# A change to a kernel

A Trainium2 kernel in raw Bass. Each change is traced through the code before it is run; then its result is given, and at the end why.

## The inputs

From the reference program:

~~~python
kernel_name = 'mk_adj_resnorm_d4_adj_256_a24c0c'
~~~

The reference program's inputs, by name, type and shape:

~~~text
x: float32 [4096, 256]
adj: int32 [4096, 4096]
L0_gnn_W: float32 [4, 256, 64]
L0_gnn_a: float32 [4, 128, 1]
L1_gnn_W: float32 [256, 256]
L1_gnn_a1: float32 [64]
L1_gnn_a2: float32 [64]
L2_gnn_W: float32 [256, 256]
L2_gnn_a_src: float32 [256, 1]
L2_gnn_a_dst: float32 [256, 1]
L2_gnn_W_bcdt: float32 [256, 384]
L2_gnn_b_bcdt: float32 [384]
L2_gnn_abp_w: float32 [128, 256]
L2_gnn_abp_b: float32 [256]
L2_gnn_cp_w: float32 [128, 1]
L2_gnn_cp_b: float32 [1]
L2_gnn_W_hz: float32 [256, 1024]
L2_gnn_b_hz: float32 [1024]
L2_gnn_out_w: float32 [512, 256]
L2_gnn_out_b: float32 [256]
L2_gnn_fe1_w: float32 [256, 512]
L2_gnn_fe1_b: float32 [512]
L2_gnn_fe_ln_g: float32 [512]
L2_gnn_fe_ln_b: float32 [512]
L2_gnn_fe2_w: float32 [512, 256]
L2_gnn_fe2_b: float32 [256]
L2_gnn_A: float32 [128]
L2_gnn_D: float32 [1]
L2_gnn_g1_w: float32 [512, 512]
L2_gnn_g1_b: float32 [512]
L2_gnn_g_ln_g: float32 [512]
L2_gnn_g_ln_b: float32 [512]
L2_gnn_g2_w: float32 [512, 256]
L2_gnn_g2_b: float32 [256]
L2_gnn_ln_g: float32 [256]
L2_gnn_ln_b: float32 [256]
L3_gnn_W: float32 [256, 256]
L3_gnn_b: float32 [256]
L3_gnn_a: float32 [256, 1]
~~~

## The kernel

This version passes the check below. Parts that the changes do not touch are left out, as marked.

~~~python
from contextlib import ExitStack
import concourse.bass as bass
from concourse import mybir
ds = bass.ds
ALU = mybir.AluOpType
ACT = mybir.ActivationFunctionType
AX = mybir.AxisListType
RMAX = bass.bass_isa.ReduceOp.max
F32 = mybir.dt.float32
BF16 = mybir.dt.bfloat16
FP8 = mybir.dt.float8e4
U8 = mybir.dt.uint8
U32 = mybir.dt.uint32
I32 = mybir.dt.int32
P = 128
N = 4096
F = 256
T = N // P
QT = 4
QUADS = T // QT
H = 4
# ... lines 22 to 24 left out
KW = PARTS * C
GT = 4
GI = GT * P
NG = N // GI
BITS = 8
Q = T // BITS
WORDS = GI // 4
ONE = 0x40404040
BIG = 2.0 ** 60
SLOPES = (0.01, 0.2, 0.2)
EPS = 1e-5
CHUNK = 8
# ... lines 37 to 43 stand in the diff
EI = ET * P
EG = T // ET
# ... lines 46 to 51 stand in the diff
def first_values_before(l):
    return sum(2 * FIRST_CHUNKS for m in TURN if m < l)
B2 = 1.0 - SLOPES[2]
# ... lines 55 to 68 left out
class Chain:
    def __init__(self, sem):
        self.sem, self.start, self.local, self.base = sem, 0, 0, 0
    def enter(self, i, per):
        self.base, self.per, self.local = self.start + i * per, per, 0
    def settle(self):
        self.start += self.local
        self.base, self.local = self.start, 0
    def leave(self, trips):
        assert self.local == self.per, (self.local, self.per)
        self.start += trips * self.per
        self.base, self.local = self.start, 0
    def next(self):
        self.local += 1
        return self.base + self.local
def gnn_kernel(nc, A, out, last_layer=3):
    with ExitStack() as ctx:
        def sb(name, shape, dt=F32):
            return ctx.enter_context(nc.sbuf_tensor(name, shape, dt))
        def sem(name):
            return ctx.enter_context(nc.semaphore(name))
        packed = sb("packed", [P, Q, N // 4], U32)
# ... lines 91 to 93 left out
        values = sb("values", [P, 2, T, 2 * KW], BF16)
# ... lines 95 to 101 left out
        arena = sb("arena", [P, T * F])
        weights = sb("weights", [P, 2, F + 2 * H])
        avec = sb("avec", [P, 2, F])
        bvec = sb("bvec", [P, F])
        scores = sb("scores", [P, 2 * H, T])
        kscores = sb("kscores", [P, H, T])
        kpass = sb("kpass", [P, 2, T])
        emul = sb("emul", [P, 2, H, T])
        cmul = sb("cmul", [P, 2, H, T])
        zrow = sb("zrow", [P, 3, H, T])
        smax = sb("smax", [P, 2, H])
        srcT = sb("srcT", [P, P])
# ... lines 114 to 120 stand in the diff
        minus_half, minus_one = exponents[:, 0:1], exponents[:, 1:1 + GT].unsqueeze(2)
        credits = sb("credits", [P, 16])
# ... lines 123 to 129 stand in the diff
        xT = tiles_room[:, 0:QT * F]
        vtmp_dve = tiles_room[:, QT * F:QT * F + CHUNK * 2 * C].rearrange("p (a n c) -> p a n c", a=2, c=C)
        ex = [vroom[:, i * QT * F:(i + 1) * QT * F].rearrange("p (t f) -> p t f", t=QT) for i in range(3)]
# ... lines 133 to 197 left out
        bank = [ctx.enter_context(nc.psum_tensor(f"bank{i}", [P, 512], F32)) for i in range(8)]
        ps_a, ps_b, ps_c, ps_d = (bank[i][:, :] for i in (5, 6, 7, 4))
        ps_o1 = [(ps_b, ps_c), (bank[0][:, :], bank[1][:, :])]
        ps_o3 = [(ps_a, ps_c), (bank[0][:, :], bank[1][:, :])]
        ps_o4 = [ps_a, bank[0][:, :]]
        ps_3T, ps_3h = [bank[2][:, :], bank[3][:, :]], [ps_d, ps_b]
        src_dram = [nc.dram_tensor(f"src_dram{l}", [H * T, P], F32)[:, :] for l in range(3)]
# ... lines 205 to 214 stand in the diff
        s_elulow = sem("elu_low")
        s_eluadd = sem("elu_added")
        s_eluexp = sem("elu_exp")
# ... lines 218 to 223 left out
        s_h = sem("h_made")
# ... lines 225 to 227 left out
        s_src = sem("src_transposed")
# ... lines 229 to 236 left out
        s_vals = sem("values_made")
        s_srow = [sem("srow_loaded0"), sem("srow_loaded1")]
        s_above = sem("above_made")
        s_sides = sem("sides_made")
        s_unit = sem("unit_multiplied")
        s_sums = sem("sums_made")
        s_quot = sem("quotients_made")
        s_out = sem("out_stored")
        s_kpass = sem("pass_scores_made")
        class E:
            pass
        E.weights, E.rows, E.last_row = sem("e_weights_loaded"), sem("e_rows_loaded"), sem("e_ln_b_loaded")
# ... lines 249 to 251 left out
        E.slice, E.bank, E.raw = sem("e_slice_multiplied"), sem("e_bank_done"), sem("e_bank_copied")
# ... lines 253 to 268 left out
        SUMS = NG * H + 1
        @block.sync
        def _(sp):
            def load_vector(dst, src):
                sp.dma_start(dst, src.partition_broadcast(P)).then_inc(s_w, 16)
            def load_weights(l):
                if l == 0:
                    for k in range(2):
                        sp.dma_start(weights[:, k, 0:F].rearrange("p (h d) -> p h d", h=H),
                                     A["L0_gnn_W"][:, k * P:(k + 1) * P, :].rearrange("h p d -> p h d"))\
                            .then_inc(s_w, 16)
                    for s in range(2):
                        for hd in range(H):
                            load_vector(avec[:, s, hd * D:(hd + 1) * D], A["L0_gnn_a"][hd, s * D:(s + 1) * D, 0])
                    return
                sp.dma_start(weights[:, :, 0:F], A[f"L{l}_gnn_W"].rearrange("(k p) f -> p k f", p=P))\
                    .then_inc(s_w, 16)
                if l == 1:
                    for s, name in enumerate(("L1_gnn_a1", "L1_gnn_a2")):
                        for hd in range(H):
                            load_vector(avec[:, s, hd * D:(hd + 1) * D], A[name])
                elif l == 2:
                    load_vector(avec[:, 0, :], A["L2_gnn_a_src"][:, 0])
                    load_vector(avec[:, 1, :], A["L2_gnn_a_dst"][:, 0])
                else:
# ... lines 294 to 300 stand in the diff
                sp.wait_ge(s_src, l + 1)
                sp.dma_start(src_dram[l], srcT[:, :]).then_inc(s_srcst, 16)
                sp.wait_ge(s_srcst, 16 * (l + 1))
                flat = src_dram[l].rearrange("a b -> (a b)")
                def load(slot, grp):
                    sp.dma_start(srow[:, slot, :], flat[ds(grp * GI, GI)].partition_broadcast(P))\
                        .then_inc(s_srow[slot], 16)
                def load_next(gg, slot):
                    sp.wait_ge(s_above, (gg * 2 + (l * H * NG + slot - 1)) * BITS)
                    load(slot, gg * 2 + slot)
                if l == 2:
                    load(0, 0)
                    load(1, 1)
                    for g in range(2, NG):
# ... lines 315 to 330 stand in the diff
            def e_matrices():
                sp.wait_ge(s_packed, T + CREDIT)
                bcdt = A["L2_gnn_W_bcdt"].rearrange("(k p) f -> p k f", p=P)
                sp.dma_start(m_bdtc[:, :, 0:SD], bcdt[:, :, 0:SD]).then_inc(E.weights, 16)
                sp.dma_start(m_bdtc[:, :, SD:2 * SD], bcdt[:, :, 2 * SD:3 * SD]).then_inc(E.weights, 16)
                for name, m in (("fe1_w", m_fe1), ("W_hz", m_hz), ("fe2_w", m_fe2), ("out_w", m_out),
                                ("g1_w", m_g1)):
                    sp.dma_start(m, A[f"L2_gnn_{name}"].rearrange("(k p) f -> p k f", p=P)).then_inc(E.weights, 16)
                sp.dma_start(m_abp, A["L2_gnn_abp_w"]).then_inc(E.weights, 16)
            def e_rows():
                sp.wait_ge(s_unit, (H + H - 1) * UNITS + CREDIT)
                sp.dma_start(m_g2, A["L2_gnn_g2_w"].rearrange("(k p) f -> p k f", p=P)).then_inc(E.weights, 16)
                sp.dma_start(w_c, A["L2_gnn_W_bcdt"].rearrange("(k p) f -> p k f", p=P)[:, :, SD:2 * SD])\
                    .then_inc(E.rows, 16)
                for dst, src in ((row_A, A["L2_gnn_A"]), (row_cp, A["L2_gnn_cp_w"][:, 0]),
# ... lines 346 to 351 left out
                    sp.dma_start(dst, src.partition_broadcast(P)).then_inc(E.rows, 16)
                for name, c in (("abp_b", c_abp), ("b_hz", c_hz), ("fe_ln_g", ln_full[:, 0:4]),
                                ("fe_ln_b", ln_full[:, 4:8]), ("g_ln_g", ln_full[:, 8:12]),
                                ("g_ln_b", ln_full[:, 12:16])):
                    sp.dma_start(c, A[f"L2_gnn_{name}"].rearrange("(c p) -> p c", p=P),
# ... lines 357 to 375 stand in the diff
                    sp.wait_ge(s_exps, 3)
                    sp.dma_start(row["ln_b"], A["L2_gnn_ln_b"].partition_broadcast(P)).then_inc(E.last_row, 16)
                    score_rows(2)
                    sp.wait_ge(E.uT, 4 * EG)
# ... lines 380 to 382 left out
            with sp.Fori(0, QUADS) as q:
                sp.wait_ge(s_xmade, q * QT + (T * NORMS[4] + QT))
                sp.dma_start(out[ds(q * (QT * P), QT * P), :].rearrange("(t p) f -> p t f", p=P),
                             x[:, ds(q * QT, QT), :]).then_inc(s_out, 16)
            sp.wait_ge(s_out, 16 * QUADS)
        loaded_weights = [16 * 10, 16 * 19, 16 * 22, 16 * 25]
        E_WEIGHTS, E_ROWS = 16 * 9, 16 * 20
        def value_parts(eng, chain, vtmp, l, kind, j0, n, p, slot):
            big, rest = vtmp[:, 0, 0:n, :], vtmp[:, 1, 0:n, :]
            factor, hd = (emul[:, kind, p:p + 1], p) if l < 3 else (emul[:, 0, 1:2], 2 * p + kind)
            e = factor[:, :, ds(j0, n)].rearrange("p a n -> p n a")
            part = [values[:, slot, ds(j0, n), kind * KW + i * C:kind * KW + (i + 1) * C] for i in range(PARTS)]
            eng.tensor_copy(big[:, :, D:C], e)
            eng.tensor_tensor(big[:, :, 0:D], h[:, ds(j0, n), hd * D:(hd + 1) * D],
                              e.to_broadcast([P, n, D]), ALU.mult).then_inc(chain.sem, 1)
            eng.wait_ge(chain.sem, chain.next())
            eng.nop(nofuse=True)
            eng.tensor_copy(part[0], big).then_inc(chain.sem, 1)
            eng.wait_ge(chain.sem, chain.next())
            eng.nop(nofuse=True)
            eng.tensor_tensor(rest, big, part[0], ALU.subtract).then_inc(chain.sem, 1)
            eng.wait_ge(chain.sem, chain.next())
            eng.nop(nofuse=True)
            eng.tensor_copy(part[1], rest).then_inc(chain.sem, 1)
            eng.wait_ge(chain.sem, chain.next())
            eng.nop(nofuse=True)
            return eng.tensor_tensor(part[2], rest, part[1], ALU.subtract)
# ... lines 410 to 419 left out
        def _(pool):
            chain = Chain(s_pool)
            pool.memset(exponents[:, 1:1 + GT], -1.0)
            for i, signal in enumerate((s_quot, s_quot)):
                pool.memset(credits[:, 12 + i:13 + i], 0.0).then_inc(signal, 1)
# ... lines 425 to 435 left out
            def make_rstd(l, q, st=lnst):
                pool.wait_ge(s_var, q + (NORMS[l] * QUADS + 1))
                pool.nop(nofuse=True)
                pool.tensor_scalar(st[:, :, 8:9], st[:, :, 7:8], EPS, None, ALU.add).then_inc(s_pool, 1)
                pool.wait_ge(s_pool, chain.next())
                pool.tensor_tensor(st[:, :, 9:10], st[:, :, 8:9],
# ... lines 442 to 456 stand in the diff
                if l < 3:
                    c = [cmul[:, s, p:p + 1, ds(g * GT, GT)].rearrange("p a n -> p n a")
                         .to_broadcast([P, GT, C]) for s in range(2)]
                    pool.tensor_tensor(quot[:, 0], sums[:, par, :, 0, :], c[0], ALU.mult)
                    pool.tensor_tensor(quot[:, 1], sums[:, par, :, 1, :], c[1], ALU.mult)\
                        .then_inc(s_pool, 1)
                    pool.wait_ge(s_pool, chain.next())
                    pool.nop(nofuse=True)
                    pool.tensor_tensor(quot[:, 2], quot[:, 0], quot[:, 1], ALU.add).then_inc(s_pool, 1)
                    pool.wait_ge(s_pool, chain.next())
                    pool.nop(nofuse=True)
                    total, inverse = quot[:, 2], quot[:, 0, :, 0:1]
                    pool.tensor_tensor(inverse, total[:, :, D:C], minus_one, ALU.pow)\
                        .then_inc(s_pool, 1)
                    pool.wait_ge(s_pool, chain.next())
                    pool.nop(nofuse=True)
                    done = pool.tensor_tensor(dst, total[:, :, 0:D], inverse.to_broadcast([P, GT, D]), ALU.mult)
                    done.then_inc(s_quot, 1)
                    return
                total = sums[:, par]
                least, inverse = (quot[:, i, :, 0:2].unsqueeze(3) for i in range(2))
                pool.tensor_scalar(least, total[:, :, :, D:C], 2e-38, None, ALU.max).then_inc(s_pool, 1)
                pool.wait_ge(s_pool, chain.next())
                pool.nop(nofuse=True)
                pool.tensor_tensor(quot[:, 1, :, 0:2], quot[:, 0, :, 0:2], minus_one.to_broadcast([P, GT, 2]), ALU.pow)\
                    .then_inc(s_pool, 1)
                pool.wait_ge(s_pool, chain.next())
# ... lines 484 to 507 stand in the diff
                        for par in range(2):
                            g = gg * 2 + par
# ... lines 510 to 538 left out
            def dense2():
# ... lines 540 to 554 left out
                def parts(j):
# ... lines 556 to 558 left out
                    at, b = (j % 2) * ET, j // (EG - 1)
# ... lines 560 to 614 left out
        def _(act):
            def copy_quad_xT(l, q):
                for half in range(2):
                    act.wait_ge(s_xtps, q * 2 + (l * 2 * QUADS + half + 2))
                    act.activation(xT[:, 2 * half:2 * half + 2].rearrange("p t k n -> p (t k n)"), bank[half][:, :],
                                   ACT.Copy).then_inc(s_xt, 1)
# ... lines 621 to 632 left out
            def stats(l):
                if l < 3:
                    act.wait_ge(s_srcps, l + 1)
                    act.activation(srcT[:, :], bank[4][:, 0:P], ACT.Copy).then_inc(s_src, 1)
# ... lines 637 to 647 left out
            def first_cast(l, u, i):
                for kind, (vtmp, _, _, part) in enumerate(first_tiles(l, u)):
# ... lines 650 to 659 stand in the diff
                        last = act.activation(above[:, k % 2, q, :], srow[:, par, :], ACT.Relu, scale=BIG,
                                              bias=kpass[:, p % 2, k * Q + q:k * Q + q + 1], saturate=False)
# ... lines 662 to 668 stand in the diff
                    for k in range(BITS):
                        above_of(k, range(Q))
                    return
                for k in range(0, BITS, 2):
# ... lines 673 to 684 left out
                        above_of(k + 1, (2, 3))
                    else:
# ... lines 687 to 700 stand in the diff
                for u in range(BITS // 2):
                    for i in range(2):
# ... lines 703 to 861 left out
            for l in range(last_layer + 1):
                if l == 3:
                    dense2()
                if l == 1:
                    for q in range(3):
# ... lines 867 to 875 stand in the diff
                    attention(l)
                elif l == 3:
# ... lines 878 to 884 left out
        def _(pe):
            def dense(l, q):
                for half in range(2):
                    for i in (2 * half, 2 * half + 1):
                        if l > 0:
                            pe.wait_ge(s_xmade, q * QT + (NORMS[l] * T + i + 1))
# ... lines 891 to 894 left out
                pe.wait_ge(s_h, q * QT + (l * T + 1))
                width = F + 2 * H
                for i in range(QT):
                    pe.wait_ge(s_xt, q * 2 + (l * 2 * QUADS + i // 2 + 1))
                    for k in range(2):
# ... lines 900 to 923 stand in the diff
                    pe.wait_ge(s_sides, at * BITS + (TURN[l] * H * UNITS + k + 1 + CREDIT))
                    pe.nop(nofuse=True)
                    for q in range(Q):
                        v = values[:, slot, k * Q + q, :]
                        start, final = (k == 0 and q == 0), (k == BITS - 1 and q == Q - 1)
                        for it in range(GT):
                            acc = bank[GT * par + it]
                            rows = slice(it * P, (it + 1) * P)
                            if l < 3:
                                pe.matmul(acc[:, 0:KW], pos[:, k % 2, q, :].bitcast(FP8)[:, rows], v[:, 0:KW],
                                          start=start, stop=final, skip_group_check=True)
                                last = pe.matmul(acc[:, KW:2 * KW], neg[:, k % 2, q, :].bitcast(FP8)[:, rows],
                                                 v[:, KW:2 * KW], start=False, stop=final, skip_group_check=True)
                            else:
# ... lines 938 to 967 stand in the diff
                def product(dst, lhsT, rhs):
                    for k in range(len(lhsT)):
                        last = pe.matmul(dst, lhsT[k], rhs[k], start=(k == 0), stop=(k == len(lhsT) - 1))
                    return last
                def rows(m, t):
# ... lines 973 to 975 left out
                def across(ps, tiles, made):
# ... lines 977 to 980 left out
                    last.then_inc(made, 1)
# ... lines 982 to 1011 left out
                def comb(j):
                    at, b = (j % 2) * ET, j // (EG - 1)
# ... lines 1014 to 1160 left out
            for i, signal in enumerate((s_unit, s_unit, s_packmm, s_packmm, s_xtps)):
                pe.transpose(bank[i][:, 0:P], ident[:, :], ident[:, :]).then_inc(signal, 1)
            for l in range(last_layer + 1):
                if l == 3:
                    dense2()
                if l < 3:
                    pe.wait_ge(s_wfix, l + 1)
# ... lines 1168 to 1174 stand in the diff
                    attention(l)
            if last_layer == 2:
                dense2()
# ... lines 1178 to 1213 stand in the diff
                if l == 1:
                    dve.wait_ge(s_eluexp, q + 1)
                    dve.scalar_tensor_tensor(out=ex[q % 3], in0=ex[q % 3], scalar=-1.0, in1=hq, op0=ALU.add,
                                             op1=ALU.max).then_inc(s_dve, 1)
                    dve.wait_ge(s_dve, chain.next())
                    dve.tensor_tensor(xq, xq, ex[q % 3], ALU.add).then_inc(s_eluadd, 1)
                    dve.wait_ge(s_eluadd, q + 1)
                else:
                    dve.tensor_tensor(xq, xq, hq, ALU.add).then_inc(s_dve, 1)
# ... lines 1223 to 1322 left out
            def stats(l):
# ... lines 1324 to 1342 left out
                dve.tensor_tensor(z, src, top, ALU.add).then_inc(s_dve, 1)
                dve.wait_ge(s_dve, chain.next())
                dve.tensor_scalar(az, z, SLOPES[l], None, ALU.mult).then_inc(s_dve, 1)
# ... lines 1346 to 1350 left out
                dve.tensor_scalar(kscores[:, :, :], dst, BIG, None, ALU.mult).then_inc(s_shift, 1)
                chain.settle()
                dve.wait_ge(s_exps, l + 1)
            def sum_parts(l, half, slot, it):
                parts = bank[GT * half + it][:, 0:2 * KW].rearrange("p (k a c) -> p k c a", k=2, a=PARTS)
# ... lines 1356 to 1362 stand in the diff
                    last = sum_parts(l, half, slot, it)
                last.then_inc(s_sums, 1)
            LINKS = {0: 2 * BITS, 1: 2 * BITS, 3: 0}
            def output_norm(q, k):
                xq, hq = (m[:, ds(q * QT, QT), :] for m in (x, h))
                if k == 2:
                    dve.wait_ge(s_quot, q + (2 * H * NG + (PASSES[3] - 1) * NG + 1 + CREDIT))
                    dve.tensor_tensor(xq, xq, hq, ALU.add).then_inc(s_dve, 1)
# ... lines 1371 to 1382 left out
                elif k in (6, 7):
                    dve.wait_ge(s_rstd, q + (NORMS[4] * QUADS + 1))
                    for i in (0, 1) if k == 6 else (2, 3):
# ... lines 1386 to 1392 stand in the diff
                    chain.enter(norm, 2)
                for k in range(BITS):
# ... lines 1395 to 1401 stand in the diff
                        first_products(l, k // 2)
                    if l == 3:
                        dve.wait_ge(s_unit, unit - 1 + CREDIT)
                        dve.tensor_scalar(edge[:, r], words, shift[0], ONE, shift[1], ALU.bitwise_and)\
                            .then_inc(s_sides, 1)
# ... lines 1407 to 1410 left out
                    else:
# ... lines 1412 to 1416 left out
                        dve.wait_ge(s_above, unit + 1)
                        dve.wait_ge(s_unit, unit - 1 + CREDIT)
                        dve.tensor_tensor(pos[:, r], edge[:, r], above[:, r].bitcast(U32), ALU.bitwise_and)\
                            .then_inc(s_dve, 1)
                        if first and k % 2 == 0:
# ... lines 1422 to 1440 stand in the diff
                with dve.Fori(first, NG // 2) as gg:
                    for par in range(2):
# ... lines 1443 to 1467 stand in the diff
                        one_pass(l, p)
                    chain.leave(H * NG)
# ... lines 1470 to 1482 left out
            def dense2():
# ... lines 1484 to 1494 left out
                def norm(n, rstd_made, tile, st, signal):
# ... lines 1496 to 1526 left out
                def hs2_of(i):
# ... lines 1528 to 1530 left out
                    made = hs2[:, i % 2]
# ... lines 1532 to 1565 left out
                def tanh_scores(r):
# ... lines 1567 to 1570 left out
                    made = dve.tensor_reduce(scores3[:, 0, r * ET:(r + 1) * ET], low3[r % 2], AX.X, ALU.add)
# ... lines 1572 to 1649 left out
                fused_norm(EG - 3)
                g_in(EG - 2, 0)
# ... lines 1652 to 1658 stand in the diff
                g_in(EG - 1, 0)
                tanh_scores(0)
# ... lines 1661 to 1696 left out
            for i, signal in enumerate((s_sides, s_sides, s_h, s_packed, s_packed)):
                dve.memset(credits[:, 3 + i:4 + i], 0.0).then_inc(signal, 1)
            for it in range(GT):
                dve.memset(bank[it][:, :], 0.0)
                last = dve.memset(bank[GT + it][:, :], 0.0)
            last.then_inc(s_const, 1)
            dve.memset(credits[:, 2:3], 0.0).then_inc(s_sums, 1)
# ... lines 1704 to 1715 stand in the diff
                    stats2()
                else:
                    stats(l)
# ... lines 1719 to 1723 left out
def kernel(**inputs):
# ... lines 1725 to 1730 left out
    for name, a in inputs.items():
        a = _np.ascontiguousarray(a)
        arrays[f"in_{name}_dram"] = a
        args[name] = nc.dram_tensor(f"in_{name}_dram", a.shape, _mybir.dt.from_np(a.dtype),
                                    kind="ExternalInput").ap()
# ... lines 1736 to 1739 left out
~~~

## The check

Each version is built for the chip and then run in the instruction-level simulator with its race detector on. The run must end, and the outputs must be finite and agree with the reference within bounds. A version can fail by a data race, a semaphore race, a deadlock, NaN or inf, wrong values, a read of memory that it has not written, or a refusal by the build. The simulator fills memory that was never written with NaN and refuses most reads of bytes that still belong to an earlier tile.

## Change 1, to the kernel above

~~~diff
--- before.py
+++ after.py
@@ -37,7 +37,6 @@
 FIRST_CHUNKS = T // CHUNK
 UNITS = NG * BITS
 PACKED_FIRST = QUADS
-PACKING = (T - PACKED_FIRST) // GT
 DI = 512
 SD = 128
 ET = 2
@@ -46,6 +45,14 @@
 CREDIT = 2
 NORMS = {1: 0, 2: 1, 4: 2}
 TURN = {0: 0, 1: 1, 3: 2}
+FRONT = [(0, 0), (0, 1), (0, 2), (0, 3), (0, 4), (1, 0), (0, 5), (0, 6), (0, 7), (1, 1)]
+PACKS = 3
+PACKING = (T - PACKED_FIRST) // PACKS
+def packs_of(at):
+    return range(PACKED_FIRST + at * PACKS, PACKED_FIRST + (at + 1) * PACKS) if at < PACKING else ()
+def packed_before(at):
+    return PACKED_FIRST + min(at, PACKING) * PACKS
+assert all(packed_before(at) >= (g + 1) * GT for at, (p, g) in enumerate(FRONT)) and packed_before(PACKING) == T
 PASSES = {0: H, 1: H, 3: H // 2}
 def values_before(l):
     return sum((H - 1) * NG for m in TURN if m < l)
@@ -114,7 +121,7 @@
         sums = sb("sums", [P, 2, GT, 2, C])
         quot = sb("quot", [P, 3, GT, C])
         vtmp_pool = sb("vtmp_pool", [P, 2, CHUNK, C])
-        prod = vtmp_pool[:, 0].rearrange("p n c -> p (n c)")[:, 0:2 * F].rearrange("p (s f) -> p s f", s=2)
+        prod = zrow[:, :, :, :].rearrange("p a h t -> p (a h t)")[:, 0:F]
         lnst2 = sb("lnst", [P, 2, QT, 16])
         lnst = lnst2[:, 0]
         exponents = sb("exponents", [P, 1 + GT])
@@ -123,7 +130,7 @@
         ident = sb("ident", [P, P])
         powers = sb("powers", [P, BITS, P], BF16)
         adj_in = arena[:, 0:4096].bitcast(I32).rearrange("p (s n) -> p s n", s=2)
-        adj_bf = arena[:, 4096:6144].bitcast(BF16).rearrange("p (s n) -> p s n", s=2)
+        adj_bf = arena[:, 4096:8192].bitcast(BF16).rearrange("p (t s n) -> p t s n", t=2, s=2)
         packed_bytes = packed[:, :, :].bitcast(U8)
         vroom = values[:, :, :, :].rearrange("p s t c -> p (s t c)").bitcast(F32)
         tiles_room = vroom[:, T * KW:]
@@ -205,10 +212,12 @@
         s_x = sem("x_loaded")
         s_w = sem("weights_loaded")
         s_wfix = sem("weights_fixed")
+        s_fold = sem("weights_times_a")
         s_adj = [sem("adj_loaded0"), sem("adj_loaded1")]
         s_adjbf = sem("adj_is_bf16")
         s_packmm = sem("pack_matmul")
         s_packed = sem("packed_stored")
+        s_banksum = sem("bank_summed")
         s_const = sem("constants_made")
         s_dve = sem("dve_chain")
         s_pool = sem("pool_chain")
@@ -294,7 +303,8 @@
                     load_vector(bvec[:, :], A["L3_gnn_b"])
             def load_adj(t):
                 for half in range(2):
-                    sp.wait_ge(s_adjbf, t * 2 + (half - 1))
+                    if t > 0:
+                        sp.wait_ge(s_adjbf, t * 2 + (half - 1))
                     sp.dma_start(adj_in[:, half, :], A["adj"][ds(t * P, P), half * 2048:(half + 1) * 2048])\
                         .then_inc(s_adj[half], 16)
             def score_rows(l):
@@ -315,16 +325,19 @@
                         sp.wait_ge(E.relu, (g - 1) * (BITS * Q))
                         load(g % 2, g)
                     return
-                first = 0
+                load(0, 0)
+                load(1, NG * FRONT[1][0] + FRONT[1][1] if l == 0 else 1)
+                first = 1
                 if l == 0:
-                    load(0, 0)
-                    load(1, 1)
-                    with sp.Fori(0, PACKING // 2) as gg:
-                        for slot in range(2):
-                            for i in range(GT):
-                                load_adj(gg * (2 * GT) + (PACKED_FIRST + slot * GT + i))
-                            load_next(gg + 1, slot)
-                    first = 1 + PACKING // 2
+                    for at in range(1, len(FRONT) - 1):
+                        for t in packs_of(at - 1):
+                            if t > PACKED_FIRST:
+                                load_adj(t)
+                        p, g = FRONT[at + 1]
+                        sp.wait_ge(s_above, at * BITS)
+                        load((at + 1) % 2, p * NG + g)
+                    first = len(FRONT) // 2
+                load_weights(l + 1)
                 with sp.Fori(first, H * NG // 2) as gg:
                     for slot in range(2):
                         load_next(gg, slot)
@@ -357,19 +370,16 @@
                                  allow_slow_non_contiguous=True).then_inc(E.rows, 16)
             sp.dma_start(x[:, :, :], A["x"].rearrange("(t p) f -> p t f", p=P)).then_inc(s_x, 16)
             load_weights(0)
-            for half in range(2):
-                sp.dma_start(adj_in[:, half, :], A["adj"][0:P, half * 2048:(half + 1) * 2048])\
-                    .then_inc(s_adj[half], 16)
-            with sp.Fori(1, PACKED_FIRST) as t:
+            for t in range(PACKED_FIRST + 1):
                 load_adj(t)
             for l in range(4):
                 if l == 1:
                     e_matrices()
                 if l < 2:
                     score_rows(l)
-                if l < min(3, last_layer):
-                    sp.wait_ge(s_h, T * (l + 1) + 1)
-                    load_weights(l + 1)
+                if l == 2:
+                    sp.wait_ge(s_h, T * 3 + 1)
+                    load_weights(3)
                 if l == 1:
                     e_rows()
                 if l == 2:
@@ -442,15 +452,15 @@
                                    minus_half.unsqueeze(2).to_broadcast([P, QT, 1]), ALU.pow)\
                     .then_inc(s_rstd, 1)
             def rstd_of_quads(l):
-                for q in range(QUADS):
+                for q in range(1, QUADS):
                     make_rstd(l, q, lnst2[:, q % 2])
                 chain.settle()
             def global_max(l):
                 n = H if l < 2 else 1
                 pool.wait_ge(s_pmax, l + 1)
                 pool.partition_all_reduce(smax[:, 1, 0:n], smax[:, 0, 0:n], P, RMAX).then_inc(s_max, 1)
-            def quotient(l, p, g, par):
-                pool.wait_ge(s_sums, p * NG + g + (TURN[l] * SUMS + 3))
+            def quotient(l, p, g, par, at=None):
+                pool.wait_ge(s_sums, (p * NG + g if at is None else at) + (TURN[l] * SUMS + 3))
                 pool.nop(nofuse=True)
                 width = F // PASSES[l]
                 dst = h[:, ds(g * GT, GT), p * width:(p + 1) * width]
@@ -484,24 +494,46 @@
                 pool.nop(nofuse=True)
                 pool.tensor_tensor(dst.rearrange("p t (k d) -> p t k d", k=2), total[:, :, :, 0:D],
                                    inverse.to_broadcast([P, GT, 2, D]), ALU.mult).then_inc(s_quot, 1)
+            def values_of(l, p, g):
+                for kind in range(2):
+                    made = value_parts(pool, chain, vtmp_pool, l, kind, g * GT, GT, p, p % 2)
+                made.then_inc(s_vals, 1)
+            def front():
+                values = {0: (0, 1, 2), 1: (3, 4, 5), 2: (6, 7)}
+                for at, (p, g) in enumerate(FRONT[:-1]):
+                    for v in values.get(at, ()):
+                        values_of(0, 1, v)
+                    quotient(0, p, g, at % 2, at)
+                pool.wait_ge(s_unit, (NG + 1) * BITS + CREDIT)
+                for g in range(2):
+                    values_of(0, 2, g)
+                for g in range(1, NG):
+                    if g > 1:
+                        values_of(0, 2, g)
+                    quotient(0, 1, g, g % 2)
+                chain.settle()
             def attention(l):
                 links = 3 if l < 3 else 2
                 per_group = VALUE_LINKS * 2 + links
                 pool.wait_ge(s_vfirst, first_values_before(l) + 2 * FIRST_CHUNKS)
-                for p in range(PASSES[l] - (l == 3)):
+                if l == 0:
+                    front()
+                for p in range(2 if l == 0 else 0, PASSES[l] - (l == 3)):
                     if p == PASSES[l] - 1:
-                        with pool.Fori(0, NG // 2) as gg:
+                        with pool.Fori(0, NG // 2 - 1) as gg:
                             for par in range(2):
                                 g = gg * 2 + par
                                 chain.enter(g, links)
                                 quotient(l, p, g, par)
-                        chain.leave(NG)
+                        chain.leave(NG - 2)
+                        quotient(l, p, NG - 2, 0)
+                        make_rstd(l + 1, 0, lnst2[:, 0])
+                        quotient(l, p, NG - 1, 1)
+                        chain.settle()
                         continue
                     pool.wait_ge(s_unit, p * UNITS + (CREDIT + TURN[l] * H * UNITS))
                     def next_values(g):
-                        for kind in range(2):
-                            made = value_parts(pool, chain, vtmp_pool, l, kind, g * GT, GT, p + 1, 1 - p % 2)
-                        made.then_inc(s_vals, 1)
+                        values_of(l, p + 1, g)
                     next_values(0)
                     chain.settle()
                     with pool.Fori(0, NG // 2 - 1) as gg:
@@ -650,10 +682,14 @@
                     act.wait_ge((s_vbig, s_vrest)[i], first_values_before(l) + 2 * u + kind + 1)
                     act.activation(part[i], vtmp[:, i], ACT.Copy).then_inc(s_vcast, 1)
                     yield
-            def group(l, p, gg, par, first=False):
+            def group(l, p, gg, par, first=False, at=None):
+                if at is None:
+                    sides, rows = gg * (2 * BITS) + (p * UNITS + par * BITS), gg * 16 + p * (NG // 2) * 16
+                else:
+                    sides, rows = at * BITS, at // 2 * 16
                 def above_of(k, qs):
                     if qs[0] == 0:
-                        act.wait_ge(s_sides, gg * (2 * BITS) + ((l * H + p) * UNITS + par * BITS + k - 1 + CREDIT))
+                        act.wait_ge(s_sides, sides + (l * H * UNITS + k - 1 + CREDIT))
                         if not first:
                             act.nop(nofuse=True)
                     for q in qs:
@@ -662,7 +698,7 @@
                     if qs[-1] == Q - 1:
                         last.then_inc(s_above, 1)
                 def row_there():
-                    act.wait_ge(s_srow[par], gg * 16 + (p * (NG // 2) + l * H * NG // 2 + 1) * 16)
+                    act.wait_ge(s_srow[par], rows + (l * H * NG // 2 + 1) * 16)
                 if not first:
                     row_there()
                     act.nop(nofuse=True)
@@ -687,14 +723,25 @@
                         row_there()
                         above_of(k, range(Q))
                         above_of(k + 1, range(Q))
+            def scores_of(l, p):
+                act.activation(kpass[:, p % 2, :], kscores[:, p, :], ACT.Copy).then_inc(s_kpass, 1)
+                act.wait_ge(s_kpass, p + (l * H + 1))
             def attention(l):
-                for p in range(H):
-                    act.activation(kpass[:, p % 2, :], kscores[:, p, :], ACT.Copy).then_inc(s_kpass, 1)
-                    act.wait_ge(s_kpass, p + (l * H + 1))
-                    if p == 0:
+                scores_of(l, 0)
+                if l == 0:
+                    scores_of(0, 1)
+                    for at, (p, g) in enumerate(FRONT):
+                        group(0, p, None, at % 2, first=(at == 0), at=at)
+                else:
+                    for par in range(2):
+                        group(l, 0, 0, par, first=(par == 0))
+                    with act.Fori(1, NG // 2) as gg:
                         for par in range(2):
-                            group(l, 0, 0, par, first=(par == 0))
-                    with act.Fori(1 if p == 0 else 0, NG // 2) as gg:
+                            group(l, 0, gg, par)
+                for p in range(1, H):
+                    if l > 0 or p > 1:
+                        scores_of(l, p)
+                    with act.Fori(1 if l == 0 and p == 1 else 0, NG // 2) as gg:
                         for par in range(2):
                             group(l, p, gg, par)
             def first_casts3():
@@ -867,9 +914,9 @@
                         elu_exp(q)
                 if l < 3:
                     for q in range(QUADS):
+                        copy_quad_xT(l, q)
                         if l == 1 and q + 3 < QUADS:
                             elu_exp(q + 3)
-                        copy_quad_xT(l, q)
                         copy_quad_h(l, q)
                 stats(l)
                 if l < 2:
@@ -900,24 +947,24 @@
                         last = pe.matmul(bank[2 + i][:, 0:width], xT[:, i, k, :], weights[:, k, 0:width],
                                          start=(k == 0), stop=(k == 1))
                     last.then_inc(s_hps, 1)
-            def pack(t, par):
+            def pack_half(t, half, b):
+                pe.wait_ge(s_adjbf, t * 2 + half + 1)
+                for k in range(half * (BITS // 2), (half + 1) * (BITS // 2)):
+                    for q in range(Q):
+                        j = k * Q + q - half * (T // 2)
+                        last = pe.matmul(bank[b][:, q * P:(q + 1) * P], adj_bf[:, t % 2, half, j * P:(j + 1) * P],
+                                         powers[:, k, :], start=(k == 0 and q == 0),
+                                         stop=(k == BITS - 1 and q == Q - 1), skip_group_check=True)
+                last.then_inc(s_packmm, 1)
+            def pack(t):
                 pe.wait_ge(s_packed, t + 1)
                 for half in range(2):
-                    pe.wait_ge(s_adjbf, t * 2 + half + 1)
-                    pe.nop(nofuse=True)
-                    for k in range(half * (BITS // 2), (half + 1) * (BITS // 2)):
-                        for q in range(Q):
-                            j = k * Q + q - half * (T // 2)
-                            last = pe.matmul(bank[6 + par][:, q * P:(q + 1) * P],
-                                             adj_bf[:, half, j * P:(j + 1) * P], powers[:, k, :],
-                                             start=(k == 0 and q == 0), stop=(k == BITS - 1 and q == Q - 1),
-                                             skip_group_check=True)
-                    last.then_inc(s_packmm, 1)
+                    pack_half(t, half, 6 + t % 2)
             def src_rows(l):
                 pe.wait_ge(s_h, T * (l + 1) + 1)
                 pe.transpose(bank[4][:, 0:P], scores[:, 0:H, :].rearrange("p h t -> p (h t)"), ident[:, :])\
                     .then_inc(s_srcps, 1)
-            def group(l, slot, par, at, packing=None, first=False):
+            def group(l, slot, par, at, packs=(), first=False):
                 for k in range(BITS):
                     if first and k % 2 == 0:
                         pe.wait_ge(s_vfirst, first_values_before(l) + k + 2)
@@ -938,30 +985,37 @@
                                 last = pe.matmul(acc[:, 0:2 * KW], edge[:, k % 2, q, :].bitcast(FP8)[:, rows], v,
                                                  start=start, stop=final)
                     last.then_inc(s_unit, 1)
-                    if packing is not None and k % 2 == 0:
-                        pack(packing + k // 2, k // 2 % 2)
+                    if 1 <= k <= 2 * len(packs):
+                        n, half = divmod(k - 1, 2)
+                        if half == 0:
+                            if at == 0:
+                                pe.wait_ge(s_src, 1)
+                                pe.wait_ge(s_packed, PACKED_FIRST + CREDIT)
+                            else:
+                                pe.wait_ge(s_banksum, PACKS * (at - 1) + n + 1)
+                        pack_half(packs[n], half, GT * (1 - par) + n)
             def one_pass(l, p):
+                begun = p == 0 or (l == 0 and p == 1)
                 if p > 0:
                     pe.wait_ge(s_vals, p * NG + values_before(l))
-                else:
+                if p == 0:
                     for par in range(2):
                         pe.wait_ge(s_sums, TURN[l] * SUMS + par + 1)
                         group(l, 0, par, par, first=(par == 0))
-                with pe.Fori(1 if p == 0 else 0, NG // 2) as gg:
+                with pe.Fori(1 if begun else 0, NG // 2) as gg:
                     for par in range(2):
                         pe.wait_ge(s_sums, gg * 2 + (p * NG + TURN[l] * SUMS + par + 1))
                         pe.nop(nofuse=True)
                         group(l, p % 2, par, gg * 2 + (p * NG + par))
             def attention(l):
                 if l == 0:
-                    pe.wait_ge(s_sums, 2)
-                    group(0, 0, 0, 0, PACKED_FIRST, first=True)
-                    for begin, end in ((1, PACKING), (PACKING, NG)):
-                        with pe.Fori(begin, end) as g:
-                            pe.wait_ge(s_sums, g + 2)
-                            pe.nop(nofuse=True)
-                            group(0, 0, 0, g, g * GT + PACKED_FIRST if end == PACKING else None)
-                    pe.wait_ge(s_sums, NG + 2)
+                    for at, (p, g) in enumerate(FRONT):
+                        if (p, g) == (1, 0):
+                            pe.wait_ge(s_vals, NG)
+                        pe.wait_ge(s_sums, at + 1)
+                        if at > 0:
+                            pe.wait_ge(s_packed, packed_before(at) + CREDIT)
+                        group(0, p, at % 2, at, packs_of(at), first=(at == 0))
                 for p in range(l == 0, PASSES[l]):
                     one_pass(l, p)
             def dense2():
@@ -1168,7 +1222,7 @@
                     for q in range(QUADS):
                         dense(l, q)
                         if l == 0:
-                            pack(q, q % 2)
+                            pack(q)
                 if l < 3:
                     src_rows(l)
                 if l != 2:
@@ -1178,36 +1232,30 @@
         @block.vector
         def _(dve):
             chain = Chain(s_dve)
-            def fold_weights(l):
+            def fold_weights(l, n):
+                k, side = divmod(n, 2)
+                col = F + side * H
                 dve.wait_ge(s_w, loaded_weights[l])
-                for k in range(2):
-                    for s in range(2):
-                        if l < 3:
-                            product = prod[:, s, :]
-                            dve.tensor_tensor(product, weights[:, k, 0:F], avec[:, s, :], ALU.mult).then_inc(s_dve, 1)
-                            dve.wait_ge(s_dve, chain.next())
-                            col = F + s * H
-                            if l < 2:
-                                dve.tensor_reduce(weights[:, k, col:col + H],
-                                                  product.rearrange("p (h d) -> p h d", h=H), AX.X, ALU.add)\
-                                    .then_inc(s_dve, 1)
-                                dve.wait_ge(s_dve, chain.next())
-                            else:
-                                dve.tensor_reduce(weights[:, k, col:col + 1], product,
-                                                  AX.X, ALU.add).then_inc(s_dve, 1)
-                                dve.wait_ge(s_dve, chain.next())
-                chain.settle()
-                dve.memset(credits[:, 8 + l:9 + l], 0.0).then_inc(s_wfix, 1)
-            def convert(t):
-                for half in range(2):
-                    dve.wait_ge(s_adj[half], (t + 1) * 16)
-                    dve.wait_ge(s_packmm, t * 2 + (half + 1))
-                    dve.tensor_scalar(adj_bf[:, half, :], adj_in[:, half, :], 0, None, ALU.is_gt)\
-                        .then_inc(s_adjbf, 1)
-            def store_packed(t, par):
+                if n > 0:
+                    dve.wait_ge(s_fold, 7 * l + 2 * n)
+                dve.tensor_tensor(prod, weights[:, k, 0:F], avec[:, side, :], ALU.mult).then_inc(s_fold, 1)
+                dve.wait_ge(s_fold, 7 * l + 2 * n + 1)
+                if l < 2:
+                    last = dve.tensor_reduce(weights[:, k, col:col + H], prod.rearrange("p (h d) -> p h d", h=H),
+                                             AX.X, ALU.add)
+                else:
+                    last = dve.tensor_reduce(weights[:, k, col:col + 1], prod, AX.X, ALU.add)
+                last.then_inc(s_fold if n < 3 else s_wfix, 1)
+            def convert(t, half):
+                dve.wait_ge(s_adj[half], (t + 1) * 16)
+                if t >= 2:
+                    dve.wait_ge(s_packmm, t * 2 + half - 3 + CREDIT)
+                dve.tensor_scalar(adj_bf[:, t % 2, half, :], adj_in[:, half, :], 0, None, ALU.is_gt)\
+                    .then_inc(s_adjbf, 1)
+            def store_packed(t, b):
                 dve.wait_ge(s_packmm, t * 2 + (2 + CREDIT))
-                dve.tensor_copy(packed_bytes[:, :, ds(t * P, P)],
-                                bank[6 + par][:, :].rearrange("p (q n) -> p q n", q=Q)).then_inc(s_packed, 1)
+                dve.tensor_copy(packed_bytes[:, :, t * P:(t + 1) * P],
+                                bank[b][:, :].rearrange("p (q n) -> p q n", q=Q)).then_inc(s_packed, 1)
             def add_to_x(l, q):
                 xq, hq = (m[:, q * QT:(q + 1) * QT, :] for m in (x, h))
                 dve.wait_ge(s_quot, l * H * NG - NG + CREDIT + q + 1)
@@ -1356,7 +1404,7 @@
                 return dve.tensor_reduce(sums[:, slot, it, :, :], parts, AX.X, ALU.add)
             def banks_ready(l, count):
                 dve.wait_ge(s_unit, count * BITS + (TURN[l] * H * UNITS + CREDIT))
-                dve.wait_ge(s_quot, count + (TURN[l] * H * NG + CREDIT - 1))
+                dve.wait_ge(s_quot, count + (TURN[l] * H * NG + CREDIT - 2))
             def evacuate(l, half, slot, count):
                 banks_ready(l, count)
                 for it in range(GT):
@@ -1386,7 +1434,7 @@
                         xt = x[:, ds(q * QT + i, 1), :]
                         dve.tensor_scalar(xt, xt, lnst[:, i, 6:7], lnst[:, i, 9:10], ALU.subtract, ALU.mult)\
                             .then_inc(s_xmade, 1)
-            def group(l, g, gg, par, banks_before, packing=None, norm=None, at_once=False, first=False):
+            def group(l, g, gg, par, banks_before, norm=None, first=False, front=None, fold=None):
                 if norm is None:
                     chain.enter(g, LINKS[l])
                 else:
@@ -1395,7 +1443,12 @@
                     unit = g * BITS + (TURN[l] * H * UNITS + k)
                     r = k % 2
                     shift = (6 - k, ALU.logical_shift_left) if k <= 6 else (1, ALU.logical_shift_right)
-                    words = packed[:, :, ds(gg * (2 * WORDS) + par * WORDS, WORDS)]
+                    if front is None:
+                        words = packed[:, :, ds(gg * (2 * WORDS) + par * WORDS, WORDS)]
+                    else:
+                        words = packed[:, :, front * WORDS:(front + 1) * WORDS]
+                    if front is not None and g > 0 and packs_of(g - 1) and k == 0:
+                        store_packed(packs_of(g - 1)[PACKS - 1], GT * par + PACKS - 1)
                     if first and k == 0:
                         dve.memset(credits[:, 2:3], 0.0).then_inc(s_sums, 1)
                     if first and k % 2 == 0:
@@ -1422,19 +1475,21 @@
                             first_lasts(l, k // 2)
                         dve.wait_ge(s_dve, chain.next())
                         dve.tensor_tensor(neg[:, r], edge[:, r], pos[:, r], ALU.bitwise_xor).then_inc(s_sides, 1)
-                    if at_once:
-                        if k == 0 and banks_before is not None:
-                            evacuate(l, banks_before, 1 - par, g)
-                    elif 1 <= k <= GT and banks_before is not None:
+                    if 1 <= k <= GT and banks_before is not None:
                         if k == 1:
                             banks_ready(l, g)
                         summed = sum_parts(l, banks_before, 1 - par, k - 1)
                         if k == GT:
                             summed.then_inc(s_sums, 1)
-                    if packing is not None and k % 2 == 0:
-                        convert(packing + k // 2)
-                    if packing is not None and k % 2 == 1:
-                        store_packed(packing + k // 2, k // 2 % 2)
+                        elif front is not None and packs_of(g):
+                            summed.then_inc(s_banksum, 1)
+                    if front is not None and packs_of(g):
+                        if k < 2 * PACKS:
+                            convert(packs_of(g)[k // 2], k % 2)
+                        if k in (4, 6):
+                            store_packed(packs_of(g)[k // 2 - 2], GT * (1 - par) + k // 2 - 2)
+                    if fold is not None and k >= GT:
+                        fold_weights(fold, k - GT)
                     if norm is not None:
                         output_norm(norm, k)
             def one_pass(l, p, first=0):
@@ -1443,25 +1498,16 @@
                         group(l, p * NG + gg * 2 + par, gg, par, 1 - par)
             def attention(l):
                 if l == 0:
-                    for par in range(2):
-                        group(0, par, 0, par, 0 if par else None, PACKED_FIRST + par * GT, at_once=True,
-                              first=(par == 0))
-                    for begin, end in ((1, PACKING // 2), (PACKING // 2, NG // 2)):
-                        with dve.Fori(begin, end) as gg:
-                            for par in range(2):
-                                group(0, gg * 2 + par, gg, par, 0,
-                                      gg * (2 * GT) + (PACKED_FIRST + par * GT) if begin == 1 else None,
-                                      at_once=True)
-                    evacuate(0, 0, 1, NG)
-                    group(0, NG, 0, 0, None)
-                    group(0, NG + 1, 0, 1, 0)
+                    for at, (p, g) in enumerate(FRONT):
+                        group(0, at, None, at % 2, 1 - at % 2 if at else None, first=(at == 0), front=g,
+                              fold=1 if at == len(FRONT) - 1 else None)
                     one_pass(0, 1, 1)
                     with dve.Fori(2, H) as p:
                         one_pass(0, p)
                     chain.leave(H * NG)
                     return
                 group(l, 0, 0, 0, None, first=True)
-                group(l, 1, 0, 1, 0)
+                group(l, 1, 0, 1, 0, fold=2 if l == 1 else None)
                 one_pass(l, 0, 1)
                 if l < 3:
                     with dve.Fori(1, H) as p:
@@ -1652,7 +1698,8 @@
                 x_stats(EG - 3)
                 g_in(EG - 2, 1)
                 g_norm(EG - 2, 0)
-                fold_weights(3)
+                dve.wait_ge(s_w, loaded_weights[3])
+                dve.memset(credits[:, 11:12], 0.0).then_inc(s_wfix, 1)
                 x_norm(EG - 3)
                 g_norm(EG - 2, 1)
                 tanh_in(0)
@@ -1704,12 +1751,15 @@
             for l in range(last_layer + 1):
                 if l == 3:
                     dense2()
-                else:
-                    fold_weights(l)
                 if l == 0:
-                    for t in range(QUADS):
-                        convert(t)
-                        store_packed(t, t % 2)
+                    for n in range(4):
+                        fold_weights(0, n)
+                    for t in range(PACKED_FIRST + 1):
+                        if t < PACKED_FIRST:
+                            for half in range(2):
+                                convert(t, half)
+                        if t > 0:
+                            store_packed(t - 1, 6 + (t - 1) % 2)
                 elif l < 3:
                     between(l)
                 if l == 2:
~~~

### Trace

1. Hunks in order.
 - Constants: `FRONT` (10 groups), `PACKS = 3`, `PACKING = 24 // 3 = 8`, helpers.
 - `prod` moves to `zrow[0:256]`; `adj_bf` grows to arena 4096:8192.
 - New semaphores `s_fold`, `s_banksum`.
 - sync: `load_adj`, `score_rows`, earlier `load_weights`.
 - Pool: `quotient(at=)`, `front()`, `make_rstd` inside the last pass.
 - ACT: `group(at=)`, `scores_of`, xT copy before `elu_exp`.
 - PE: `pack_half` into the idle half of the banks, `FRONT` loop.
 - DVE: `fold_weights(l, n)`, `convert(t, half)`, `store_packed(t, b)`, `banks_ready` one lower, group with `front` and `fold`.

2. Constants. `packed_before(at)` = 8, 11, 14, 17, 20, 23, 26, 29, 32, 32. Needs 4(g+1) are 4, 8, 12, 16, 20, 4, 24, 28, 32, 8. The assert holds, with equality at at=4 and at=8. `adj_bf` is 4096 words, so 8192 bf16 = 2x2x2048. Other users of arena 6144:8192 are in left-out lines.

3. Are adjacency loads ordered? `load_adj(t)` half waits for 2t+half-1 conversions, which is exactly (t-1, half). Conversion (t, half) waits for 2t+half-3 half-packs plus 2 credits, exactly (t-2, half), matching `t % 2`. Packs 9, 10 load at at=1, 11..13 at at=2, 29..31 at at=8; pack 8 is loaded before. Each is issued after an above count that earlier groups supply, so there is no cycle. Closed.

4. Score rows. Load of group at+1 goes to slot (at+1)%2 after `s_above` = 8*at, so group at-1 is done. ACT waits (at//2+1)*16. After the loop, gg=5 slot 0 waits 72 and loads flat row 10 = (1,2). In layer 1, `load(0, 0)` and `load(1, ...)` lost their above wait. Could they overwrite rows still read? `sp.wait_ge(s_src, l + 1)` follows the h work of layer 1, which follows quotients, units, sides, and DVE's `s_above` waits for all 32 groups. Closed. The same `s_src` wait puts `load_weights(l + 1)` after all dense products.

5. Fold. Per layer `s_fold` goes 7l+1..7l+7: product, reduce, three times, then product; the fourth reduce signals `s_wfix`. Waits 7l+2n and 7l+2n+1 match. `zrow` was last read by DVE before `s_exps`, which DVE waits for in `stats`. Layer 1's fold waits 304 on `s_w`, with all 19 loads issued before the Fori. Closed.

6. PSUM. Group at accumulates in 4*par.., packing uses 4*(1-par)+n. At at=1, n=0 waits `s_banksum` 1, n=2 waits 3; DVE gives 1, 2, 3 at k=1, 2, 3. At at=7 the waits are 19..21, and the increments total 21. At at=0 PE waits `s_src` 1 for bank 4 and `s_packed` 10 for banks 6, 7. Group at+1 reuses the banks only after `packed_before(at + 1) + CREDIT`. No two engines touch one bank together here.

7. Cycle among PE and DVE? DVE k=4 stores pack 0, done by PE after unit 2; its conversions came at DVE k=0, 1. DVE k=6 stores pack 1, done after PE unit 4. The third pack ends after PE unit 6 and is stored at k=0 of the next group. All these sides are already made. No cycle.

8. Sums and quotients. `banks_ready(count)` overwrites the slot of group count-3, so it needs count-2 quotients; with 2 credits that is `count`, the new value. PE waits at+1 on `s_sums`, Pool at+3: both fit credits 1 + 1. At=9 is done as p=1, g=1: 9+3, par 1. Correct.

9. Values. All eight of pass 1 are made before quotient 2; PE waits `s_vals` 8 at at=5. Pass 2 overwrites slot 0 after `(NG + 1) * BITS + CREDIT` = 74, when groups 0..8 are done. Quotient (1,0) writes h columns whose values were read at at=0. `s_vals` reaches 16 for p=2. Closed.

10. Pool's last pass: three trips of two, `leave(6)`, quotient 30, then rstd of quad 0, then quotient 31. Does DVE need quotient 31 to give that variance? `banks_ready` at count 32 needs `s_quot` 32, thus quotients 0..29, and quad 0's `add_to_x` needs only its own. The body of the norm loop is partly left out, but its printed waits go by q. ACT: `scores_of(0, 1)` fills `kpass[:, 1]` before use; p=2 rewrites half 0 after group 9. Correct.

11. Who writes the bytes of `words`? Group g reads packs up to 4g+3. At=2 needs 11, stored at k=4 of group 1. At=3 needs 15, stored at k=6 of group 2. At=4 needs 19, the third of 17, 18, 19, and that is stored by
 `store_packed(packs_of(g - 1)[PACKS - 1], GT * par + PACKS - 1)`
 at k=0 of group 4 itself. At=8 needs 31, likewise stored at k=0 of group 8. At=7 needs 27, stored at k=6 of group 6.

12. Is there a wait between that store and the read? The store is `tensor_copy(...).then_inc(s_packed, 1)`. After it, at at=4, `first` is False, so no credit memset or first products run; the next DVE work is the layer 0 edge made from `words` at k=0. The only DVE waits printed there are `s_above`, `s_unit` and `s_dve` ones, and they stand after it or concern older work. `s_packed` is waited on by PE and sync, never by DVE in the printed lines. PE's wait for `packed_before(4) + CREDIT` = 22 reaches DVE only through units of group 4, later than the k=0 read.

13. Does queue order cover it? The Trainium skill, on the Vector engine page, says the DRAIN does not make a same-engine read after write safe: the tail of a just-written tile is read stale unless a semaphore or an intervening op stands between. Here pack 19 is the last 128 bytes of each 512-byte block. The kernel elsewhere waits on `s_dve` after such writes. Before the change, pack 31 was stored at k=7 of group 5, with many chained waits before group 7 read it; the change removes that distance. The edge instruction itself is in left-out lines 1412 to 1416, so a wait on `s_packed` there cannot be excluded, though the old schedule gave it no purpose and its count would have to follow the new packing.

14. Weighing. Counts, banks, rows and chains agree. What remains is the unordered read of `packed` directly behind its DVE store, at at=4 and at=8, met on every schedule. The forecast is a data race on `packed` between `store_packed` and the edge instruction; the doubt is the unseen edge lines.

Verdict before the run: it fails with a data race (chance of passing: 38 in 100).

### Result

The version failed with a data race.

~~~text
RaceCondition: Single-core race (core 0)
READ(packed) without proper synchronization with prior op WRITE(packed) which is DVE instruction #231, but this READ is only synchronized with DVE instructions through #229.
Prior Instruction I-22294 : DVE TensorCopy wait:S[pack_matmul]>=42 out=[dt.uint8@packed_set+2432:[[16384, 128], [4096, 4], [1, 128]]] in=[dt.float32@bank2_set:[[512, 128], [1, 512]]]  update:S[packed_stored]++1
Current Instruction I-22295 : DVE TensorScalarPtr out=[dt.uint32@rings_set:[[3088, 128], [1, 512]]] in=[dt.uint32@packed_set+512:[[4096, 128], [1024, 4], [1, 128]], 6, 1077952576] op0=AluOpType.logical_shift_left reverse0=False op1=AluOpType.bitwise_and reverse1=False apply_transpose=False is_tensor_scalar_addr=False is_scalar_tensor_tensor=False is_tensor_tensor_scan=False negate_second_output=False  update:S[dve_chain]++1
~~~

## Trying a fix

Steps 11 to 13 found this fault. DVE #231 writes packed bytes from 2432, so pack 19, out of bank2 after pack_matmul 42. I-22295 reads words from 512, so `front` 4, synchronized only through #229. A repair can await the store's `s_packed` increment; at=8 shares the line.

~~~diff
--- before.py
+++ after.py
@@ -1450,4 +1450,5 @@
                     if front is not None and g > 0 and packs_of(g - 1) and k == 0:
                         store_packed(packs_of(g - 1)[PACKS - 1], GT * par + PACKS - 1)
+                        dve.wait_ge(s_packed, packed_before(g) + CREDIT)
                     if first and k == 0:
                         dve.memset(credits[:, 2:3], 0.0).then_inc(s_sums, 1)
~~~

At group 4 the wait is 20 + 2 = 22, the two credits plus packs 0 to 19; at group 8 it is 34, which includes pack 31. Only DVE raises `s_packed` in the printed lines, and the counted store stands before the wait, so no cycle arises and no later increment can race. The stores at k=4 and k=6 have chained waits before their bytes are read. The main risk is a second fault that this one hid, in the arena, the norms or the left-out lines. Chance of passing: 80 in 100.

The patched version failed with a data race.

~~~text
RaceCondition: Single-core race (core 0)
WRITE(quot) without proper synchronization with prior op READ(quot) which is Pool instruction #133, but this WRITE is only synchronized with Pool instructions through #132.
Prior Instruction I-654 :  PL TensorTensor out=[dt.float32@hv_set+2056:[[8224, 128], [257, 4], [1, 64]]] in=[dt.float32@quot_set+520:[[780, 128], [65, 4], [1, 64]], dt.float32@quot_set:[[780, 128], [65, 4], [0, 64]]] op=AluOpType.mult  update:S[quotients_made]++1
Current Instruction I-657 :  PL TensorTensor out=[dt.float32@quot_set:[[780, 128], [1, 260]]] in=[dt.float32@sums_set+520:[[1040, 128], [130, 4], [1, 65]], dt.float32@cmul_set+12:[[256, 128], [1, 4], [0, 65]]] op=AluOpType.mult 
~~~

### A second try, on top of the first

The first fault is gone: this message names `quot`, another race that the first hid. Pool I-654 writes h from 2056 = 8 * 257, so quotient (0, 2), and still reads `quot`; I-657 reads cmul from 12, so quotient (0, 3), and overwrites `quot[:, 0]`. No `values_of` stands between at=2 and at=3. The `s_sums` wait used to supply the order, because `banks_ready(4)` held back the sums of group 3 until quotients 0 to 2 were counted. `banks_ready` with `CREDIT - 2` needs only quotients 0 and 1. That bound is right for the `sums` slots, so the missing order belongs in Pool: each quotient must wait for the `s_quot` of the one before. One line in `quotient` also covers the last passes, where quotients likewise follow each other.

~~~diff
--- before.py
+++ after.py
@@ -461,4 +461,5 @@
                 pool.partition_all_reduce(smax[:, 1, 0:n], smax[:, 0, 0:n], P, RMAX).then_inc(s_max, 1)
             def quotient(l, p, g, par, at=None):
+                pool.wait_ge(s_quot, (p * NG + g if at is None else at) + (TURN[l] * H * NG + CREDIT))
                 pool.wait_ge(s_sums, (p * NG + g if at is None else at) + (TURN[l] * SUMS + 3))
                 pool.nop(nofuse=True)
~~~

Quotient number n of the run waits for n + 2 on `s_quot`: two credits and the n quotients before it. Layers 0 and 1 give 32 each, which `TURN[l] * H * NG` counts, and in `front` the numbers run 0 to 8 by `at`, then 9 to 15. All counted increments come earlier on Pool, so no cycle and no late increment arises. Left-out calls likely keep this order. The remaining risk is a third hidden fault further on, in the norms, the arena or layer 1. Chance of passing: 74 in 100.

The patched version passed the check.

The run confirms that both reported orders are now supplied; it was not made on a chip. The patch cures both faults and keeps the lowered `banks_ready` bound. The pair at `at` = 8, where `front` is 7, and the last passes were not tested alone. The `s_packed` wait stands at `at` = 1 to 8, though only `at` = 4 and `at` = 8 read the pack just stored. "each quotient must wait" is too strong: where `values_of` stands between two quotients, its chained `s_pool` waits already order them. DVE gives up starting the edge read behind the store, and Pool the unwaited start of back-to-back quotients.

## Why change 1 failed

The rule for `packed` comes from the message and from the Trainium skill's Vector engine page: program order and the DRAIN do not make a same-engine read after write safe. Before the change, a whole group with chained `s_dve` waits stood between the last store and its reader.

The rule for `quot` that the check applies: a buffer that one Pool instruction reads may be overwritten by a later one only after a wait or an explicit drain that shows the reader complete. The wait may count the reader's own increment, or one that comes after the reader's completion, such as that of a later Pool compute instruction. For a chip the case is weaker. The Trainium skill's GPSIMD page says that a core starts the next instruction only when it has finished its own share, and both instructions here cover all 128 partitions, so each core overwrites only what it has itself finished reading. Harm on a chip is not shown for `quot` (not run).

The page measured stale tails on trn2 with no wait between two ops. Here the read reaches the copy's last-written bytes only near the end of its own 512-word stream, so whether a chip would return stale bytes is not settled (not run). The order of the `packed` pair is unguarded all the same.

The trace in hindsight. The forecast was right. Steps 11 to 13 decided it and hold: they found a pack stored at k = 0 of the very group that reads it, with no `s_packed` wait on DVE. The same pattern at `at` = 8 with pack 31 follows from the code; no run tested it alone. One clause of step 3 is false: packs 8, 9 and 10 are loaded before sync waits on any `s_above` count. Only packs 11 to 31 are issued after one. The loads stay free of a cycle, and the forecast does not rest on that clause.

Step 13 left a doubt about the unseen edge lines, which the first message settles: the read has no wait.

Step 8 recounted the lowered `banks_ready` only for the `sums` slots. It did not ask whether consecutive Pool quotients, which all reuse `quot`, had relied on the stricter count. The run of the first try shows that they had, so step 14 was wrong to leave the read of `packed` as the one thing open. The patched version has a wait for each of the two orders.

To carry over. When a change moves a store later in a DVE stream so that it directly precedes its reader, compute which bytes each trip reads, and require between the two an explicit drain on DVE or a semaphore wait on DVE itself that is met only after the store has completed. A host assert on counts, or a wait that only PE makes, does not order that pair. When a change lowers a wait's count, recheck every buffer that the stricter count ordered, also those on other engines, and not only the one for which the new bound was computed.
